# A change to a kernel

A Trainium2 kernel in raw Bass. Each change is traced through the code before it is run; then its result is given, and at the end why.

## The inputs

From the reference program:

~~~python
kernel_name = 'mk_macaron_d1_jaxref_r4_24a286'
~~~

The reference program's inputs, by name, type and shape:

~~~text
L0_attn_x: float32 [2, 2048, 256]
L0_attn_Wq: float32 [256, 256]
L0_attn_bq: float32 [256]
L0_attn_Wk: float32 [256, 256]
L0_attn_bk: float32 [256]
L0_attn_Wv: float32 [256, 256]
L0_attn_bv: float32 [256]
L0_attn_Wo: float32 [256, 256]
L0_attn_bo: float32 [256]
L0_ffn_gate_w: float32 [16, 256]
L0_ffn_Wg: float32 [16, 512, 256]
L0_ffn_Wu: float32 [16, 512, 256]
L0_ffn_Wd: float32 [16, 256, 512]
L0_ffn_Ws_g: float32 [512, 256]
L0_ffn_Ws_u: float32 [512, 256]
L0_ffn_Ws_d: float32 [256, 512]
~~~

## The kernel

This version passes the check below. Parts that the changes do not touch are left out, as marked.

~~~python
from contextlib import ExitStack
import numpy as np
B, S, D = 2, 2048, 256
N = B * S
P = 128
NT = N // P
TPB = S // P
NQ = NT // 4
E, F = 16, 512
CAP = S * 2 // E
H, HD = 16, 16
VW = HD + 1
DC = D // P
FC = F // P
ROW = D + E
WQ = 16
EPS = 1e-5
# ... lines 18 to 24 stand in the diff
BIASED = 62
TURNED = 16
NBITS = 30
# ... lines 28 to 32 left out
class Signal:
    def __init__(self, sem, by):
        self.sem, self.by, self.base, self.total = sem, by, 0, 0
    def part(self, ins, amount):
        ins.then_inc(self.sem, amount)
        self.total += amount
    def done(self, ins):
        self.part(ins, self.by)
    def bump(self, eng):
# ... lines 42 to 48 stand in the diff
class Steps:
    def __init__(self, sem, names):
        self.sem, self.names, self.K = sem, names, len(names)
        self.at = {n: k for k, n in enumerate(names)}
# ... lines 53 to 57 left out
    def wait(self, eng, name, i, d=0):
        v = self.value(name, i, d)
        if isinstance(v, int) and v <= 0:
            return
        eng.wait_ge(self.sem, v)
    def done(self, ins, name):
        assert self.names[self.next] == name, (self.names[self.next], name)
        self.next = (self.next + 1) % self.K
        ins.then_inc(self.sem, 1)
    def skip(self, eng, i, names):
        first = self.at[names[0]]
        v = i * self.K + first
        if v > 0:
            eng.wait_ge(self.sem, v)
# ... lines 72 to 74 left out
        eng.sem_inc(self.sem, len(names))
# ... lines 76 to 82 left out
class Program:
    def __init__(self, nc, ins, out):
        import concourse.bass as bass
        from concourse import mybir
        self.nc, self.bass, self.ins, self.out = nc, bass, ins, out
# ... lines 88 to 90 left out
        def dram(name, shape):
            return nc.dram_tensor(name, shape, self.f32, kind="Internal").ap()
        self.x1 = dram("x_after_ffn1", [N, D])
# ... lines 94 to 96 left out
        self.shift = dram("shift", [B * H, 2, S])
    def counter(self, name, by=1):
        if name not in self.signals:
            self.signals[name] = Signal(self.own.sem(name), by)
        return self.signals[name]
    def region(self, st, name, size):
        at = self.nc.sbuf_base + -self.nc.sbuf_base % 32
        st.sb(name, [P, size // 4])
        assert self.nc.sbuf_base == at + size
        return lambda n_, shape, dt, off=0: self.nc.alloc_sbuf_tensor_at(
            f"{name}_{n_}_{self.nc.next_id()}", shape, dt, offset=at + off)
    def settle(self, eng):
        eng.sem_inc(self.settled, 1)
    def scope(self):
        st = ExitStack()
        nc = self.nc
        tag = f"{nc.next_id()}_"
        st.sb = lambda name, shape, dt=self.f32: st.enter_context(nc.sbuf_tensor(tag + name, shape, dt))
        st.ps = lambda name, shape, dt=self.f32: st.enter_context(nc.psum_tensor(tag + name, shape, dt))
        st.sem = lambda name: st.enter_context(nc.semaphore(tag + name))
        st.steps = lambda name, names: Steps(st.sem(name), names)
# ... lines 118 to 120 left out
    def load_stack(self, eng, dst, a, b, head, sem):
        tab, ds = self.head_rows(a, b), self.bass.ds
        for lo, n in ((0, 2 * HD), (2 * HD, HD)) if a == 0 else ((0, HD), (HD, 2 * HD)):
            eng.dma_start(dst[lo:lo + n, :].bitcast(self.f32), tab[0:n, ds(head - b * H, 1), :]).then_inc(sem, 16)
# ... lines 125 to 128 left out
    def load_constants(self, st):
        nc, ALU = self.nc, self.ALU
        self.ident = st.sb("ident", [P, P])
        self.tri = st.sb("tri", [P, P], self.bf16)
        self.ones = st.sb("ones", [P, P], self.bf16)
        self.ones32 = st.sb("ones32", [P, P])
        G = P // WQ
        route = st.sb("route", [P, P + G + 8 + 1 + B * E + P])
# ... lines 137 to 141 left out
        self.same_expert = route[:, P + G + 9 + B * E:]
        self.bits = st.sb("bits", [P, NBITS], self.i32)
        self.powers = st.sb("powers", [P, NBITS])
# ... lines 145 to 154 stand in the diff
            s_in, s_id, s_gate, s_cast = self.own.sem("in"), self.own.sem("ident_in"), self.own.sem("gate_in"), self.own.sem("cast")
            @blk.sync
            def _(sp):
                def load_x(q):
                    self.counter(f"x{q}", 16).done(sp.dma_start(self.first_x[:, q, :, :], self.ins["x"].rearrange("(q t p) d -> q p t d", t=4, p=P)[q]))
                load_x(0)
                sp.dma_start(self.ident[:, :], self.ins["c_ident"]).then_inc(s_id, 16)
                sp.dma_start(raw[:, :], self.ins["c_masks"]).then_inc(s_in, 16)
                sp.dma_start(self.bits[:, :], self.ins["c_bits"]).then_inc(s_in, 16)
                sp.dma_start(gate[:, :, :], self.ins["gate_wT"].rearrange("(c p) e -> p c e", p=P)).then_inc(s_gate, 16)
                sp.dma_start(route[:, :], self.ins["c_route"]).then_inc(s_id, 16)
                for q in range(1, EARLY):
# ... lines 167 to 169 left out
            def _(g):
                for tt in range(TPB):
                    g.memset(self.tile_of[:, tt, :], float(tt))
            @blk.vector
            def _(dve):
                dve.memset(self.ones32[:, :], 1.0)
                dve.memset(self.eps[:, :], EPS)
                dve.memset(self.gate[:, :, :].bitcast(self.f32), 0.0).then_inc(s_cast, 1)
                dve.wait_ge(s_in, 32)
                for k, m in enumerate((self.tri, self.ones)):
                    dve.tensor_copy(m[:, :], raw[:, k * P:(k + 1) * P])
# ... lines 181 to 183 left out
                at = 3 * 2 * E
                dve.tensor_copy(self.gate[:, :, at:at + E], gate[:, :, :]).then_inc(s_cast, 1)
                dve.wait_ge(s_cast, 2)
# ... lines 187 to 193 stand in the diff
        KN = 6
        with self.scope() as t, nc.Block() as blk:
            KB = 1024
            region = lambda name, size: self.region(t, name, size)
            base = nc.sbuf_base + -nc.sbuf_base % 32
            assert base == self.stage_at
            weights_at = [region("weights0", 24 * KB)]
            raw = [t.sb("raw_g", [P, DC, F]), t.sb("raw_u", [P, DC, F])]
            columns_at = [region(f"columns{h}", 32 * KB) for h in range(2)]
            raw.append(t.sb("raw_d", [P, FC, D]))
            assert nc.sbuf_base == base + XQ_AT
            hidden_at = region("hidden", 32 * KB)
            weights_at.append(region("weights1", 24 * KB))
            XT = [columns_at[h]("XT", [P, J, DC, W], f32r) for h in range(2)]
            wts = [weights_at[k]("wts", [P, 6, DC * F], f32r) for k in range(2)]
            xn_all = weights_at[0]("xn", [P, KN, 4, D], f32)
            hT = [hidden_at(f"hT{h}", [P, 2, FC, W], f32r, 16 * KB * h) for h in range(2)]
            xq_all = hidden_at("xq", [P, J, 4, D], f32)
            gl, hf = t.sb("gl", [P, 2, W]), t.sb("hf", [P, 2, W])
            eo = t.sb("eo", [P, 2, 4, D])
# ... lines 214 to 218 left out
            st6, mv = t.sb("st6", [P, 2, 4, 6]), t.sb("mv", [P, 2, 4, 2])
            std, rstd, shift = (t.sb(n_, [P, 2, 4]) for n_ in ("std", "rstd", "shift"))
# ... lines 221 to 233 left out
            pG, pU = (lambda b: pGU[:, b, :]), (lambda b: pGU[:, 2 + b, :])
# ... lines 235 to 238 left out
            def xq(q):
                return held(q) if ready else (self.first_x if q < first else xq_all)[:, q, :, :]
            def xn(q):
# ... lines 242 to 249 left out
            s_x = [sig(f"x{q}", 16) for q in range(J)]
# ... lines 251 to 254 left out
            s_so = [sig(f"shared_out{k}", 16) for k in range(2)]
            s_rows = [sig(f"gathered{k}", 64) for k in range(2)]
            s_sc = [sig(f"scattered{k}", 64) for k in range(2)]
            s_lg, s_lgT = sig("pe_lg"), sig("act_lgT")
            s_LT, s_L, s_turned, s_T, s_G, s_U, s_D, s_tot, s_rpe = (sig("pe_" + n_) for n_ in
                ("LT", "L", "rows", "T", "G", "U", "D", "tot", "route"))
            s_std, s_xn, s_xh, s_ex, s_gelu, s_hh, s_wh = (sig("act_" + n_) for n_ in
                ("std", "xn", "xh", "ex", "gelu", "hh", "wh"))
            s_st6, s_mv, s_rstd, s_shift, s_xl, s_soft, s_rowed, s_mul, s_hl, s_ev, s_wl, s_wt, s_dif, s_cnt, s_v, s_go, s_hot, s_idx = (
# ... lines 264 to 270 left out
            TE = TPB * E
# ... lines 272 to 277 left out
            hi, lo = t.sb("hi", [P, B * TE], bf16), t.sb("lo", [P, B * TE], bf16)
# ... lines 279 to 405 left out
            tv, xv, ov = quads(self.table[:, 0:D]), quads(x), quads(out)
# ... lines 407 to 413 left out
            def _(sp):
                def load_x(q):
                    s_x[q].done(sp.dma_start(xq(q), xv[q]))
                def load_weight(e, w):
                    s_wl.wait(sp, 3 * (e - 1) + w + 1)
                    s_raw[w].done(sp.dma_start(raw[w][:, :, :], expert_src[w][e]))
                def load_residual(d):
                    s_so[d % 2].wait(sp, d // 2)
# ... lines 422 to 433 left out
                for w in range(3):
                    s_wls.wait(sp, w + 1)
                    s_raw[w].done(sp.dma_start(raw[w][:, :, :], expert_src[w][0]))
                with nc.allow_non_contiguous_dma(reason="64-byte rows"):
                    for b in range(B):
                        for j in range(4):
                            s_scores.part(sp.dma_start(self.table[:, D:ROW].rearrange("(b j t p) e -> b j p t e", b=B, t=4, p=P)[b][j],
# ... lines 441 to 444 left out
                    load_weight(1, w)
                for d in range(4, J):
                    load_residual(d)
# ... lines 448 to 457 stand in the diff
                    if q >= ready:
                        t_.wait_ge(*s_xn.at(q - ready + 1))
# ... lines 460 to 465 left out
                    for j in range(4):
                        for c in range(DC):
                            m = t_.transpose(pT(q, c)[:, j * P:(j + 1) * P], xn(q)[:, j, c * P:(c + 1) * P], self.ident[:, :])
                    s_LT.done(m)
                def logits(q):
                    t_.wait_ge(*s_xl.at(2 * (q + 1)))
                    b, r = q // 4, q % 4
                    for c in range(DC):
# ... lines 474 to 490 left out
                def gu(s, f, hook={}):
                    i = s - 1
                    n, k, col = 4 * i + f, slot(i), column(i)
                    if f == 0:
# ... lines 495 to 497 left out
                        else:
                            s_wl.wait(t_, 3 * (i - J) + 2)
# ... lines 500 to 509 left out
                def rows_down(d, q, c, to):
                    k = slot(d)
                    rows_ = slice(q * P, (q + 1) * P)
                    return self.product3(t_, to, hT[0][:, d % 2, c, rows_], hT[1][:, d % 2, c, rows_],
                                         weight(k, 2, 0)[:, c, :], weight(k, 2, 1)[:, c, :], c == 0, c == FC - 1)
                def down(s, h, hook={}):
                    d = s - 2
                    if h == 0:
# ... lines 518 to 520 left out
                        else:
                            s_wl.wait(t_, 3 * (d - J) + 3)
# ... lines 523 to 532 left out
                def last_down(d):
                    t_.wait_ge(*s_hl.at(4 * d + FC - 1))
                    s_wl.wait(t_, 3 * (d - J) + 3)
# ... lines 536 to 544 left out
                def turn(item, c):
                    if c == 0:
                        s_rows[item % 2].wait(t_, (item - J) // 2 + 1)
                    if item > J:
                        s_xl.wait(t_, 2 * (item - 1) + c + 1)
# ... lines 550 to 579 left out
                for s in range(J + 1, NI + 2):
                    if s <= NI:
                        gu(s, 0)
                        gu(s, 1)
                    if s < NI:
                        turn(s, 0)
                        turn(s, 1)
                    if s > NI:
                        last_down(NI - 1)
                    elif s > J + 1:
                        down(s, 0)
                        down(s, 1)
# ... lines 592 to 597 stand in the diff
                    n = q - ready
                    a.wait_ge(*s_mv.at(n + 1))
                    s_rstd.wait(a, n - 1)
                    s_std.done(a.activation(std[:, n % 2, :], mv[:, n % 2, :, 1], ACT.Sqrt, bias=self.eps[:, :]))
                def normalize(q):
                    n = q - ready
                    a.wait_ge(*s_shift.at(n + 1))
                    if ready:
# ... lines 606 to 609 left out
                    for j in range(4):
                        m = a.activation(xn(q)[:, j, :], xq(q)[:, j, :], ACT.Identity, bias=shift[:, n % 2, j:j + 1],
                                         scale=rstd[:, n % 2, j:j + 1])
                    s_xn.done(m)
                def columns(q):
                    a.wait_ge(*s_LT.at(q + 1))
                    for c in range(DC):
                        s_xh.done(a.activation(XT[0][:, q, c, :], pT(q, c), ACT.Copy))
                def gathered(item):
                    s_U.wait(a, 4 * (item - 1))
                    for c in range(DC):
                        s_T.wait(a, 2 * (item - J) + c + 1)
# ... lines 622 to 630 left out
                def hidden(s, f):
# ... lines 632 to 637 left out
                    if f == 0:
                        s_D.wait(a, 2 * (i - 1))
                    s_hh.done(a.activation(hT[0][:, i % 2, f, :], hf[:, f % 2, :], ACT.Copy))
                def split(item, w):
                    s_raw[w].wait(a, item - J + 2)
# ... lines 643 to 646 left out
                    elif w < 2:
                        s_U.wait(a, 4 * (item - 1))
                    else:
                        s_D.wait(a, 2 * (item - 1))
# ... lines 651 to 682 left out
                a.wait_ge(*s_xn.at(J - ready))
                for s in range(1, NI + 1):
                    if s == J + 1:
                        gathered(J)
                    if J < s < NI:
# ... lines 688 to 692 left out
                        split(J, s - 1)
                    if J < s < NI:
                        gathered(s)
# ... lines 696 to 701 stand in the diff
                    n = q - ready
                    if not ready:
                        v.wait_ge(*s_x[q].at(1))
                    s_mv.wait(v, n - 1)
                    for j in range(4):
                        m = v.bn_stats(st6[:, n % 2, j, :], xq(q)[:, j, :])
                    s_st6.done(m)
                    v.wait_ge(*s_st6.at(n + 1))
                    s_std.wait(v, n - 1)
                    s_shift.wait(v, n - 1)
                    self.settle(v)
                    for j in range(4):
                        m = v.bn_aggr(mv[:, n % 2, j, :], st6[:, n % 2, j, :])
                    s_mv.done(m)
                def scale(q):
                    n = q - ready
                    v.wait_ge(*s_std.at(n + 1))
                    s_xn.wait(v, n - 1)
                    s_rstd.done(v.reciprocal(rstd[:, n % 2, :], std[:, n % 2, :]))
                    v.wait_ge(*s_rstd.at(n + 1))
                    s_shift.done(v.scalar_tensor_tensor(shift[:, n % 2, :], mv[:, n % 2, :, 0], -1.0, rstd[:, n % 2, :],
                                                        ALU.mult, ALU.mult))
                def low_columns(q):
                    for c in range(DC):
                        v.wait_ge(*s_xh.at(2 * q + c + 1))
                        s_xl.done(v.tensor_tensor(XT[1][:, q, c, :], pT(q, c), XT[0][:, q, c, :].bitcast(f32), ALU.subtract))
# ... lines 728 to 775 left out
                def gathered(item):
                    for c in range(DC):
                        v.wait_ge(*s_xh.at(2 * item + c + 1))
                        s_xl.done(v.tensor_tensor(XT[1][:, column(item), c, :], turned(c),
                                                  XT[0][:, column(item), c, :].bitcast(f32), ALU.subtract))
                def evacuate(s, h):
                    d = s - 2
                    k = d % 2
                    if h == 0:
                        if d < J:
                            v.wait_ge(*s_res[k].at(d // 2 + 1))
                        else:
                            s_so[k].wait(v, J // 2)
                            s_sc[k].wait(v, (d - J) // 2)
                            s_wt.wait(v, d - J + 1)
                    v.wait_ge(*s_D.at(2 * d + h + 1))
# ... lines 792 to 798 left out
                def evacuate_last(d):
                    k = d % 2
                    s_sc[k].wait(v, (d - J) // 2)
# ... lines 802 to 806 left out
                def gate_weights(item):
                    s_ev.wait(v, 2 * (item - 1))
                    col = xr[:, item % 2, :, :].rearrange("p q w -> p w q")[:, D + item - J:D + item - J + 1, :]
                    s_wt.done(v.tensor_copy(wt[:, item % 2, :].unsqueeze(1), col))
                def split(item, w):
                    s_wh.wait(v, 3 * (item - J + 1) + w + 1)
# ... lines 813 to 881 left out
                for s in range(J + 1, NI + 2):
# ... lines 883 to 889 left out
                    if s < NI:
                        gathered(s)
                        split(s, 1)
                    if s > NI:
                        evacuate_last(NI - 1)
# ... lines 895 to 897 left out
                    if s < NI:
                        gate_weights(s)
                        split(s, 2)
                    if s <= NI:
                        mul(s, 2)
# ... lines 903 to 908 stand in the diff
                    k, e = item % 2, item - J
                    if e >= 2:
                        s_T.wait(g, 2 * (e - 1))
                        s_wt.wait(g, e - 1)
                    self.settle(g)
                    rows_ = idx[:, e, :, :].rearrange("p b h -> p (b h)")
                    for q in range(4):
                        s_rows[k].part(g.indirect_dma_start(xr[:, k, q, :], None, self.table[:, :],
                                                            bass.IndirectOffsetOnAxis(rows_[:, q:q + 1], 0)), 16)
                def scatter(item):
                    k, e = item % 2, item - J
                    if e == 0:
                        for n_ in range(2):
                            s_so[n_].wait(g, J // 2)
                    else:
                        s_sc[1 - k].wait(g, (e - 1) // 2 + 1)
                    rows_ = idx[:, e, :, :].rearrange("p b h -> p (b h)")
                    for q in range(4):
                        if item == NI - 1:
                            g.wait_ge(*s_evq.at(q + 1))
                            self.settle(g)
# ... lines 930 to 937 stand in the diff
                        s_wh.done(g.tensor_copy(weight(1, w, 0), raw[w][:, :, :]))
                    s_wh.wait(g, w + 1)
                    n = weight(1, w, 0).shape[1] // 2
                    for half in range(2):
                        part = slice(half * n, (half + 1) * n)
                        m = g.tensor_tensor(weight(1, w, 1)[:, part, :], raw[w][:, part, :], weight(1, w, 0)[:, part, :].bitcast(f32),
                                            ALU.subtract)
                    s_wls.done(m)
                for q in range(ready, J):
                    if ready:
                        split_shared(q - ready)
                    g.wait_ge(*s_xn.at(q - ready + 1))
                    if not ready and q >= KN:
                        s_stored[q % KN].wait(g, 1)
                    s_stored[ring(q)].done(g.dma_start(tv[q], xn(q)))
                    if not ready and 3 <= q <= 5:
# ... lines 954 to 966 left out
                for s in range(J + 1, NI + 2):
                    if J + 1 < s + 1 < NI and s > J:
# ... lines 969 to 971 left out
        for made in self.signals.values():
            made.base = made.total
    def projections(self, st, x):
        nc, ALU, ACT, bass, AX = self.nc, self.ALU, self.ACT, self.bass, self.AX
# ... lines 976 to 992 stand in the diff
            half = [both[:, :, h, :, :] for h in range(2)]
            squares = t.sb("squares", [P, 6, W], bf16)
            norm, top = t.sb("norm", [P, J // 2]), t.sb("top", [P, 1])
            best, prod = t.sb("best", [1, 2]), t.sb("prod", [1, 1])
            zero, warm = self.sq_at("zero", [B * H, 512], f32), t.sb("warm", [1, 1])
            pX = t.ps("pX", [P, DC, W])
            pQ = t.ps("pQ", [P, 3, W])
# ... lines 1000 to 1014 stand in the diff
            s_clear = self.s_clear
            xv = x.rearrange("(q t p) d -> q p t d", t=4, p=P)
            @blk.sync
# ... lines 1018 to 1024 stand in the diff
                        sp.wait_ge(*s_lo.at(n + 1))
                    else:
                        sp.wait_ge(*s_last.at(n - POOL_LOW + 1))
                    bb, cc = q // (J // B), q % (J // B)
# ... lines 1029 to 1036 stand in the diff
                        load(k + 1)
                    part = slice(k * W, (k + 1) * W)
                    s_trig[min(k, 1)].done(sp.dma_start(trig[:, :, part], self.ins["c_rope"][:, :, part]))
                sp.wait_ge(*s_clear.at(1))
                s_zero.done(sp.dma_start(self.shift.rearrange("h c (k s) -> h (c k) s", s=512),
                                         zero[:, :].unsqueeze(1).to_broadcast([B * H, 2 * S // 512, 512])))
                load(3)
                for q in range(J):
                    if q + 4 < J:
                        load(q + 4)
                    for half_ in range(2):
                        store(2 * q + half_)
                        if (q, half_) in HEAD_AFTER:
                            hh = HEAD_AFTER.index((q, half_))
                            sp.wait_ge(*s_clear.at(3))
                            sp.wait_ge(*s_zero.at(1))
# ... lines 1053 to 1055 left out
            def _(t_):
                def turn(q):
                    t_.wait_ge(*s_xn.at(q + 1))
                    for c in range(DC):
                        s_xl.wait(t_, 2 * (q - 1) + c + 1)
                        for j in range(4):
                            m = t_.transpose(pX[:, c, j * P:(j + 1) * P], xn[:, q % 2, j, c * P:(c + 1) * P], self.ident[:, :])
                        s_T.done(m)
# ... lines 1064 to 1070 stand in the diff
                        m = self.product3(t_, pQ[:, n % 3, :], w[0][:, c, cols], w[1][:, c, cols],
                                          xT[0][:, q % 2, c, :], xT[1][:, q % 2, c, :], c == 0, c == DC - 1)
# ... lines 1073 to 1079 stand in the diff
                            t_.matmul(pQ[:, 0, :], w[h][:, c, cols], xT[0][:, 0, c, :], start=(c, h) == (0, 0), stop=False)
                    for c in range(DC):
                        t_.wait_ge(*s_xl.at(c + 1))
                        m = t_.matmul(pQ[:, 0, :], w[0][:, c, cols], xT[1][:, 0, c, :], start=False, stop=c == DC - 1)
                    s_Q.done(m)
                def values(q):
                    for r in range(2):
                        s_ve.wait(t_, 2 * (q - 1) + r + 1)
                        for j in range(2):
                            tok = slice((2 * r + j) * P, (2 * r + j + 1) * P)
                            for c in range(DC):
                                m = self.product3(t_, pV[:, r, j, :], xT[0][:, q % 2, c, tok], xT[1][:, q % 2, c, tok],
                                                  w[0][:, c, 2 * D:], w[1][:, c, 2 * D:], c == 0, c == DC - 1)
                        s_V.done(m)
                def norms(q):
                    t_.wait_ge(*s_sq.at(4 * (q + 1)))
                    s_norm.wait(t_, q // 2)
                    for a_ in range(2):
                        at = 64 * a_ + 32 * (q % 2)
# ... lines 1099 to 1106 stand in the diff
                        m = t_.transpose(pX[:, c, j * P:(j + 1) * P], xn[:, 0, j, c * P:(c + 1) * P], self.ident[:, :])
                        if j == 3:
                            s_T.done(m)
# ... lines 1110 to 1123 left out
                norms(J - 1)
                t_.wait_ge(*s_top.at(1))
                s_tt.done(t_.transpose(pN[0:1, 0:P], top[:, :], self.ident[:, :]))
# ... lines 1127 to 1141 stand in the diff
                def columns(q):
                    s_V.wait(a, 2 * (q - 1))
                    for c in range(DC):
                        a.wait_ge(*s_T.at(2 * q + c + 1))
                        s_xh.done(a.activation(xT[0][:, q % 2, c, :], pX[:, c, :], ACT.Copy))
                def square(n):
                    a.wait_ge(*s_turn.at(n + 1))
                    s_N.wait(a, (n - 6) // 4 + 1)
                    a.wait_ge(*s_c.at(1))
                    s_sq.done(a.activation(squares[:, n % 6, :], pQ[:, n % 3, :], ACT.Square, bias=bias[:, n % 4:n % 4 + 1]))
                def high(n):
                    a.wait_ge(*(s_y.at(n + 1) if n < 2 * J - 1 else s_last_y.at(1)))
                    self.s_rows[n % KS].wait(a, n // KS)
                    s_hi.done(a.activation(half[0][:, n % KS, :, :], turns[n % 3][:, 0:2, :], ACT.Copy))
                def value(q):
                    for r in range(2):
                        a.wait_ge(*s_V.at(2 * q + r + 1))
                        dst = self.vres[:, 4 * q + 2 * r:4 * q + 2 * r + 2, 0:H * VW].rearrange("p t (h w) -> p t h w", w=VW)
                        a.wait_ge(*s_clear.at(2))
# ... lines 1161 to 1170 stand in the diff
                    square(4 * q + 1)
                    if q >= 1:
                        high(2 * q - 1)
                    if q + 2 < J:
                        deviation(q + 2)
                    if q + 1 < J:
                        columns(q + 1)
# ... lines 1178 to 1182 left out
                    value(q)
                high(2 * J - 1)
                a.activation(warm[:, :], self.eps[0:1, :], ACT.Exp)
# ... lines 1186 to 1211 stand in the diff
                    for c in range(DC):
                        v.wait_ge(*s_xh.at(2 * q + c + 1))
                        s_xl.done(v.tensor_tensor(xT[1][:, q % 2, c, :], pX[:, c, :], xT[0][:, q % 2, c, :].bitcast(f32), ALU.subtract))
                def rotate(n):
                    q, u, k = n // 4, n % 2, n // 2 % 3
                    v.wait_ge(*s_Q.at(n + 1))
                    v.wait_ge(*s_c.at(1))
                    if n < 4 * (S // W):
                        v.wait_ge(*(s_trig[1].at(S // W - 1) if q else s_trig[0].at(1)))
                    s_lo.wait(v, n // 2 - 2)
                    at = (q % (J // B)) * W
                    for to, cs in ((u, 0), (3 - u, 1)):
                        m = v.scalar_tensor_tensor(turns[k][:, to, :], pQ[:, n % 3, :], bias[:, n % 4:n % 4 + 1],
                                                   trig[:, cs, at:at + W], ALU.add, ALU.mult)
                    s_turn.done(m)
                def largest(q):
                    v.wait_ge(*s_N.at(q + 1))
                    s_norm.done(v.tensor_reduce(norm[:, q // 2:q // 2 + 1], pN[:, :], AX.X, ALU.max))
                s_set.done(v.memset(head_of[:, :], 0.0))
# ... lines 1231 to 1241 stand in the diff
                    if q + 2 < J:
                        statistics(q + 2)
                        scale(q + 2)
                    if q + 1 < J:
                        low_columns(q + 1)
# ... lines 1247 to 1250 left out
                def low(n):
                    v.wait_ge(*s_hi.at(n + 1))
                    s_last.done(v.tensor_tensor(half[1][:, n % KS, :, :], turns[n % 3][:, 0:2, :],
                                                half[0][:, n % KS, :, :].bitcast(f32), ALU.subtract))
                k = (2 * J - 1) % 3
                s_turn.wait(v, 4 * J)
                v.tensor_tensor(turns[k][:, 0, :], turns[k][:, 0, :], turns[k][:, 2, :], ALU.subtract)
                s_last_y.done(v.tensor_tensor(turns[k][:, 1, :], turns[k][:, 1, :], turns[k][:, 3, :], ALU.add))
# ... lines 1259 to 1264 left out
                s_flag.done(v.tensor_reduce(best[:, :], pN[0:1, 0:P].rearrange("p (a h) -> p a h", a=2), AX.X, ALU.max))
                v.wait_ge(*s_flag.at(1))
                s_flag.done(v.tensor_tensor(prod[:, :], best[:, 0:1], best[:, 1:2], ALU.mult))
                v.wait_ge(*s_flag.at(2))
                s_flag.done(v.tensor_scalar(self.unsafe[:, :], prod[:, :], SAFE_NORMS, None, ALU.is_gt))
                low(POOL_LOW + 2)
# ... lines 1271 to 1280 stand in the diff
                s_clear.done(g.memset(heads[:, :, :, HD:HD + 1], 1.0))
                s_clear.done(g.memset(self.sk[:, 0, :, :].bitcast(f32), 1.0))
                def turned(n):
                    k = n % 3
                    g.wait_ge(*s_turn.at(2 * (n + 1)))
                    g.tensor_tensor(turns[k][:, 0, :], turns[k][:, 0, :], turns[k][:, 2, :], ALU.subtract)
                    s_y.done(g.tensor_tensor(turns[k][:, 1, :], turns[k][:, 1, :], turns[k][:, 3, :], ALU.add))
                def low(n):
                    g.wait_ge(*s_hi.at(n + 1))
                    s_lo.done(g.tensor_tensor(half[1][:, n % KS, :, :], turns[n % 3][:, 0:2, :],
                                              half[0][:, n % KS, :, :].bitcast(f32), ALU.subtract))
# ... lines 1292 to 1295 left out
    def load_projection_weights(self, sp):
        s_w = self.counter("proj_w", 16)
        s_w.done(sp.dma_start(self.qkv_raw[:, :, 0:2 * D], self.ins["WqkT"].rearrange("(c p) f -> p c f", p=P)))
        s_w.done(sp.dma_start(self.qkv_raw[:, :, 2 * D:], self.ins["WvT"].rearrange("(c p) f -> p c f", p=P)))
    def exact_shift(self):
        nc, ALU, ACT, bass, AX = self.nc, self.ALU, self.ACT, self.bass, self.AX
        KR, NEG = 3 * HD, -1e30
        OFF = S - P
        with self.scope() as t, nc.Block() as blk:
# ... lines 1305 to 1316 left out
            s_ld, s_st, s_go = self.own.sem("load"), self.own.sem("store"), self.own.sem("go")
            s_mask, s_ident, s_again = self.own.sem("mask"), self.own.sem("ident"), self.own.sem("again")
# ... lines 1319 to 1328 left out
            def _(sp):
                def run(sp):
# ... lines 1331 to 1334 left out
                    def head(b, h):
# ... lines 1336 to 1338 left out
                        dve_h.wait(sp, "lo", h)
# ... lines 1340 to 1343 left out
                    for h in range(4):
                        sp.dma_start(self.shift_rows(0, h), self.shift[h]).then_inc(s_again, 16)
# ... lines 1346 to 1348 left out
            def _(g):
# ... lines 1350 to 1356 left out
            def _(v):
# ... lines 1358 to 1381 left out
            def _(t_):
                def run(t_):
                    t_.wait_ge(s_mask, 2)
                    t_.wait_ge(s_ident, 1)
                    def head(b, h):
                        with t_.Fori(0, TPB) as q:
                            dve_t.wait(t_, "query", h * TPB + q)
# ... lines 1389 to 1394 left out
                        dve_t.wait(t_, "max", h * TPB + (TPB - 1))
# ... lines 1396 to 1398 left out
    def load_head(self, sp, g, hh, cols, loaded):
        k, pair, base = g % 2, hh // 2, 64 * (hh % 2)
# ... lines 1401 to 1411 left out
        at = 64 * (hh % 2) + 3 * HD
# ... lines 1413 to 1415 left out
    def attention(self, x, out):
        nc, ALU, ACT, bass = self.nc, self.ALU, self.ACT, self.bass
        f32, f32r, sig = self.f32, self.f32r, self.counter
# ... lines 1419 to 1424 left out
        with self.scope() as t, nc.Block() as blk:
# ... lines 1426 to 1432 left out
            st6, mv = t.sb("st6", [P, 4, 6]), t.sb("mv", [P, 4, 2])
            var, half_var, root, square, shift = (t.sb(n_, [P, 4]) for n_ in ("var", "half_var", "root", "square", "shift"))
            seed = t.sb("seed", [P, 4], self.i32)
            wo = [t.sb(f"wo{h}", [P, DC, D], f32r) for h in range(2)]
            bias, bias_v = t.sb("bias", [P, D]), t.sb("bias_v", [P, DC])
            turned_at = self.region(t, "turned", 4 * 1024)
            yT = [turned_at(f"yT{h}", [P, 512], f32r, 2048 * h) for h in range(2)]
            raw = turned_at("raw", [P, DC, D], f32)
# ... lines 1441 to 1476 left out
            first = {j: min(n for n, i_ in enumerate(items) if i_[0] == j) for j in range(len(blocks))}
# ... lines 1478 to 1544 left out
            s_w, s_b = sig("attn_w", 16), sig("attn_bias", 16)
# ... lines 1546 to 1554 left out
            s_copy, s_rs, s_y, s_yq, s_free, s_yT, s_wh, s_xb = (sig("attn_dve_" + n_) for n_ in
# ... lines 1556 to 1560 left out
            def _(sp):
# ... lines 1562 to 1604 left out
            def _(t_):
# ... lines 1606 to 1659 left out
                def project(m_, c, r):
                    t_.wait_ge(*s_wh.at(2))
                    k, n_ = split_no[m_, c], place[m_, c, r]
# ... lines 1663 to 1666 left out
                    else:
                        s_free.wait(t_, n_)
# ... lines 1669 to 1689 left out
            def _(a):
# ... lines 1691 to 1704 left out
            def _(g):
# ... lines 1706 to 1718 left out
            def _(v):
                blocks_of = lambda a_: a_.rearrange("p (k d) -> p k d", d=2 * HD)
                flat = lambda a_: a_.rearrange("p k d -> p (k d)")
                def turn(j, part=slice(0, 512)):
                    v.wait_ge(*s_O.at(final[j] + 1))
                    s_y.wait(v, j)
# ... lines 1725 to 1739 left out
                def split(m, c, part=slice(0, 512), again=0):
# ... lines 1741 to 1744 left out
                    v.wait_ge(*s_y.at(last_of(m, c) + 1 + again))
# ... lines 1746 to 1756 left out
                def add(m, c, r):
# ... lines 1758 to 1769 left out
                def statistics(m):
                    v.wait_ge(*s_free.at(place[m, 1, 1] + 1))
                    for j in range(4):
                        i = v.bn_stats(st6[:, j, :], mine_of(m)[:, j, :])
                    link(i)
                    self.settle(v)
                    for j in range(4):
                        i = v.bn_aggr(mv[:, j, :], st6[:, j, :])
                    link(i)
# ... lines 1779 to 1793 left out
                for n in range(NW):
# ... lines 1795 to 1800 left out
                    if n == 60:
                        v.wait_ge(*s_w.at(1))
                        s_wh.done(v.tensor_copy(wo[0][:, :, :], raw[:, :, :]))
                        v.wait_ge(*s_wh.at(1))
# ... lines 1805 to 1825 left out
    def attn(self, x, out):
        sig = self.counter
        with self.scope() as st:
            assert nc_at(self.nc) == self.stage_at
            self.sq_at, self.sk_at = (self.region(st, n_, 32 * 1024) for n_ in ("sq", "sk"))
            self.sq = self.sq_at("rows", [P, 2, 2, S], self.f32r)
            self.sk = self.sk_at("rows", [P, 2, 2, S], self.f32r)
            self.s_clear = sig("pool_clear")
            self.vres = st.sb("vres", [P, NT, H * VW + 16])
            self.rows_at = self.region(st, "rows", 32 * 1024)
            assert nc_at(self.nc) == self.stage_at + XQ_AT + 32 * 1024
            self.unsafe = st.sb("unsafe", [1, 1], self.i32)
# ... lines 1838 to 1840 left out
            self.projections(st, x)
            self.exact_shift()
            self.attention(x, out)
def build(nc, ins, out):
    prog = Program(nc, ins, out)
# ... lines 1846 to 1852 stand in the diff
    a = {k: np.asarray(v) for k, v in inputs.items()}
    p = np.arange(P)
    same = (p[:, None] % E == p[None, :] % E) & (p[:, None] // (P // B) == p[None, :] // (P // B))
    masks = np.concatenate([p[:, None] <= p[None, :], np.ones((P, P))], 1).astype(np.float32)
# ... lines 1857 to 1864 left out
    by_half = lambda w: w.reshape(H, 2, HF, -1).transpose(1, 2, 0, 3).reshape(D, -1)
# ... lines 1866 to 1883 left out
def kernel(**inputs):
# ... lines 1885 to 1889 left out
    ins = {n: nc.dram_tensor(n, a.shape, mybir.dt.from_np(a.dtype), kind="ExternalInput").ap()
# ... lines 1891 to 1895 left out
~~~

## The check

Each version is built for the chip and then run in the instruction-level simulator with its race detector on. The run must end, and the outputs must be finite and agree with the reference within bounds. A version can fail by a data race, a semaphore race, a deadlock, NaN or inf, wrong values, a read of memory that it has not written, or a refusal by the build. The simulator fills memory that was never written with NaN and refuses most reads of bytes that still belong to an earlier tile.

## Change 1, to the kernel above

~~~diff
--- before.py
+++ after.py
@@ -18,7 +18,8 @@
 SAFE_NORMS = 14000.0
 XQ_AT = 100 * 1024
 EARLY = 2
-WARM = 32
+WARM = 64
+LEAD_AT = 16 * 1024
 QKV_AT = 216 * 1024
 AHEAD, READY = 4, 5
 LOADS = 30
@@ -42,7 +43,7 @@
         eng.sem_inc(self.sem, self.by)
         self.total += self.by
     def at(self, n):
-        return self.sem, self.base + n * self.by
+        return self.sem, self.base + int(n * self.by)
     def wait(self, eng, n):
         if n > 0:
             eng.wait_ge(*self.at(n))
@@ -145,10 +146,14 @@
         self.gate = st.sb("gate", [P, DC, 7 * 2 * E], self.f32r)
         self.eps = st.sb("eps", [P, 1])
         self.tile_of = st.sb("tile_of", [P, TPB, E], self.bf16)
+        self.lead = st.sb("lead", [P, 2, 4])
         self.settled = st.sem("settled")
         self.stage_at = nc.sbuf_base + -nc.sbuf_base % 32
         self.first_x = nc.alloc_sbuf_tensor_at("first_x", [P, EARLY, 4, D], self.f32, offset=self.stage_at + XQ_AT)
         self.xn_ahead = nc.alloc_sbuf_tensor_at("xn_ahead", [P, AHEAD, 4, D], self.f32, offset=self.stage_at)
+        self.lead_w = [nc.alloc_sbuf_tensor_at(f"lead_w{h}", [P, DC, 3 * D], self.f32r, offset=self.stage_at + LEAD_AT + h * DC * 3 * D * 4)
+                       for h in range(2)]
+        self.lead_x = nc.alloc_sbuf_tensor_at("lead_x", [P, 4, D], self.f32, offset=self.stage_at + LEAD_AT + 2 * DC * 3 * D * 4)
         self.qkv_raw = nc.alloc_sbuf_tensor_at("qkv_raw", [P, DC, 3 * D], self.f32, offset=QKV_AT)
         with self.scope() as t, nc.Block() as blk:
             raw, gate = t.sb("raw", [P, 2 * P]), t.sb("gate_raw", [P, DC, E])
@@ -187,7 +192,7 @@
                 dve.tensor_tensor(self.gate[:, :, at + E:at + 2 * E], gate[:, :, :], self.gate[:, :, at:at + E].bitcast(self.f32),
                                   ALU.subtract).then_inc(s_cast, 1)
                 dve.wait_ge(s_cast, 3)
-    def ffn(self, x, out, first=0, ready=0, following=None):
+    def ffn(self, x, out, first=0, ready=0, lead=False):
         nc, ALU, ACT, AX, bass = self.nc, self.ALU, self.ACT, self.AX, self.bass
         f32, f32r, bf16 = self.f32, self.f32r, self.bf16
         J, NI, W = NQ, NQ + E, 4 * P
@@ -448,10 +453,15 @@
                 for e in range(2, E):
                     for w in range(3):
                         load_weight(e, w)
-                if following:
-                    following(sp)
+                if lead:
+                    self.load_projection_weights(sp)
+                    s_wl.wait(sp, 3 * E)
+                    for k in range(2):
+                        s_so[k].wait(sp, J // 2 + 1)
+                    self.counter("proj_x_first", 16).done(sp.dma_start(self.lead_x[:, :, :], ov[0]))
                 for k in range(2):
-                    s_sc[k].wait(sp, E // 2)
+                    s_sc[k].wait(sp, E // 2 - k / 2)
+                    s_so[k].wait(sp, J // 2 + 1)
             @blk.tensor
             def _(t_):
                 def turn_x(q):
@@ -592,6 +602,10 @@
                     if s <= NI:
                         gu(s, 2)
                         gu(s, 3)
+                if lead:
+                    for _ in range(WARM):
+                        t_.matmul(pG(0)[:, 0:TPB * E], self.ones[:, :], self.tile_of[:, :, :].rearrange("p t e -> p (t e)"),
+                                  start=True, stop=True)
             @blk.scalar
             def _(a):
                 def deviation(q):
@@ -696,6 +710,13 @@
                         split(s, 2)
                     hidden(s, 2)
                     hidden(s, 3)
+                if lead:
+                    s_D.wait(a, 2 * (NI - 1))
+                    s_wl.wait(a, 3 * E)
+                    self.counter("proj_w", 16).wait(a, 2)
+                    s_wh.done(a.activation(self.lead_w[0][:, :, :], self.qkv_raw[:, :, :], ACT.Copy))
+                    s_mv.wait(a, J + 1)
+                    s_std.done(a.activation(std[:, J % 2, :], mv[:, J % 2, :, 1], ACT.Sqrt, bias=self.eps[:, :]))
             @blk.vector
             def _(v):
                 def statistics(q):
@@ -903,6 +924,28 @@
                         mul(s, 3)
                         low(s, 2)
                         low(s, 3)
+                if lead:
+                    self.counter("proj_w", 16).wait(v, 2)
+                    s_wh.wait(v, 3 * (E + 1) + 1)
+                    s_wl.done(v.tensor_tensor(self.lead_w[1][:, :, :], self.qkv_raw[:, :, :], self.lead_w[0][:, :, :].bitcast(f32),
+                                              ALU.subtract))
+                    self.counter("proj_x_first", 16).wait(v, 1)
+                    s_mv.wait(v, J)
+                    for j in range(4):
+                        m = v.bn_stats(st6[:, J % 2, j, :], self.lead_x[:, j, :])
+                    s_st6.done(m)
+                    s_st6.wait(v, J + 1)
+                    s_std.wait(v, J)
+                    self.settle(v)
+                    for j in range(4):
+                        m = v.bn_aggr(mv[:, J % 2, j, :], st6[:, J % 2, j, :])
+                    s_mv.done(m)
+                    s_std.wait(v, J + 1)
+                    s_rstd.done(v.reciprocal(self.lead[:, 0, :], std[:, J % 2, :]))
+                    s_rstd.wait(v, J + 1)
+                    s_shift.done(v.scalar_tensor_tensor(self.lead[:, 1, :], mv[:, J % 2, :, 0], -1.0, self.lead[:, 0, :],
+                                                        ALU.mult, ALU.mult))
+                    s_shift.wait(v, J + 1)
             @blk.gpsimd
             def _(g):
                 def gather(item):
@@ -930,8 +973,12 @@
                         elif q % 2 == 0:
                             g.wait_ge(*s_ev.at(2 * item + q // 2 + 1))
                             self.settle(g)
-                        s_sc[k].part(g.indirect_dma_start(out, bass.IndirectOffsetOnAxis(rows_[:, q:q + 1], 0), eo[:, k, q, :],
-                                                          None, compute_op=ALU.add), 16)
+                        sent = g.indirect_dma_start(out, bass.IndirectOffsetOnAxis(rows_[:, q:q + 1], 0), eo[:, k, q, :],
+                                                    None, compute_op=ALU.add)
+                        if item == NI - 1 and q < 2:
+                            s_so[q].done(sent)
+                        else:
+                            s_sc[k].part(sent, 16)
                 def split_shared(w):
                     if ready:
                         s_raw[w].wait(g, 1)
@@ -976,17 +1023,19 @@
         f32, f32r, bf16, sig = self.f32, self.f32r, self.bf16, self.counter
         J, W, KS = NQ, 4 * P, ROWS_RING
         with self.scope() as t, nc.Block() as blk:
-            w = [t.sb(f"w{h}", [P, DC, 3 * D], f32r) for h in range(2)]
-            raw = self.qkv_raw
+            w = self.lead_w
             trig = t.sb("trig", [P, 2, S])
             bias = t.sb("bias", [P, 4])
             head_of = t.sb("head_of", [P, 32], bf16)
-            xq = t.sb("xq", [P, 3, 4, D])
+            xq_ring = t.sb("xq", [P, 2, 4, D])
+            xq = lambda q: xq_ring[:, q % 3 - 1, :, :] if q % 3 else self.lead_x[:, :, :]
             xn = t.sb("xn", [P, 2, 4, D])
             st6, mv = t.sb("st6", [P, 2, 4, 6]), t.sb("mv", [P, 2, 4, 2])
             std, rstd, shift = (t.sb(n_, [P, 2, 4]) for n_ in ("std", "rstd", "shift"))
+            rstd_of = lambda q: rstd[:, q % 2, :] if q else self.lead[:, 0, :]
+            shift_of = lambda q: shift[:, q % 2, :] if q else self.lead[:, 1, :]
             xT = [self.sk_at(f"xT{h}", [P, 2, DC, W], f32r, (16 + 8 * h) * 1024) for h in range(2)]
-            turn_pair = self.sq_at("turns", [P, 2, 4, W], f32, 16 * 1024)
+            turn_pair = t.sb("turn_pair", [P, 2, 4, W])
             turn_last = t.sb("turns", [P, 4, W])
             turns = [turn_pair[:, 0, :, :], turn_pair[:, 1, :, :], turn_last[:, :, :]]
             both = self.rows_at("halves", [P, KS, 2, 2, W], f32r)
@@ -1000,15 +1049,14 @@
             pV = t.ps("pV", [P, 2, 2, D])
             pN = t.ps("pN", [P, W])
             s_x = [sig(f"proj_x{k}", 16) for k in range(3)]
-            s_w, s_c, s_zero = sig("proj_w", 16), sig("proj_const", 16), sig("proj_zero", 16)
+            s_c, s_zero = sig("proj_const", 16), sig("proj_zero", 16)
             s_n0 = sig("proj_act_first")
-            s_x0 = [sig(f"proj_x_first{j}", 16) for j in range(2)]
             s_trig = [sig("proj_trig_first", 16), sig("proj_trig", 16)]
             s_T, s_Q, s_V, s_N, s_tt = (sig("proj_pe_" + n_) for n_ in ("T", "Q", "V", "N", "top"))
             s_std, s_xn, s_xh, s_sq, s_hi, s_ve = (sig("proj_act_" + n_) for n_ in ("std", "xn", "xh", "sq", "hi", "v"))
             s_set, s_st6, s_mv, s_rstd, s_shift, s_xl, s_turn, s_norm, s_top, s_flag = (
                 sig("proj_dve_" + n_) for n_ in ("set", "stats", "mv", "rstd", "shift", "xl", "turn", "norm", "top", "flag"))
-            s_wh, s_wl, s_y, s_lo = (sig("proj_pool_" + n_) for n_ in ("wh", "wl", "y", "lo"))
+            s_y, s_lo = (sig("proj_pool_" + n_) for n_ in ("y", "lo"))
             s_last, s_last_y = sig("proj_dve_lo"), sig("proj_dve_y")
             POOL_LOW = 2 * J - 3
             HEAD_AFTER = ((4, 0), (4, 1), (5, 0), (5, 1))
@@ -1018,7 +1066,7 @@
             def _(sp):
                 def load(q):
                     s_xn.wait(sp, q - 2)
-                    s_x[q % 3].done(sp.dma_start(xq[:, q % 3, :, :], xv[q]))
+                    s_x[q % 3].done(sp.dma_start(xq(q), xv[q]))
                 def store(n):
                     q, a_ = n // 2, n % 2
                     if n < POOL_LOW:
@@ -1029,8 +1077,6 @@
                     dst = self.qk[a_].rearrange("(b n p) s -> b p n s", n=4, b=B)[bb]
                     from_ = both[:, n % KS, :, :, :].rearrange("p h u w -> p (h u) w").bitcast(f32)
                     self.s_rows[n % KS].done(sp.dma_start(dst[:, :, cc * W:(cc + 1) * W], from_))
-                for j in range(2):
-                    s_x0[j].done(sp.dma_start(xq[:, 0, 2 * j:2 * j + 2, :], xv[0][:, 2 * j:2 * j + 2, :]))
                 s_c.done(sp.dma_start(bias[:, :], self.ins["b_rows"]))
                 for k in range(S // W):
                     if k < 2:
@@ -1064,7 +1110,6 @@
                 def rows(n):
                     q, k = n // 4, n % 4
                     t_.wait_ge(*s_xl.at(2 * (q + 1)))
-                    t_.wait_ge(*s_wl.at(1))
                     s_sq.wait(t_, n - 2)
                     for c in range(DC):
                         cols = slice(k * P, (k + 1) * P)
@@ -1073,7 +1118,6 @@
                     s_Q.done(m)
                 def first_rows():
                     cols = slice(0, P)
-                    t_.wait_ge(*s_wl.at(1))
                     for c in range(DC):
                         t_.wait_ge(*s_xh.at(c + 1))
                         for h in range(2):
@@ -1099,8 +1143,6 @@
                         for u in range(2):
                             m = t_.matmul(pN[at:at + 32, :], head_of[:, :], squares[:, (4 * q + 2 * a_ + u) % 6, :], start=u == 0, stop=u == 1)
                     s_N.done(m)
-                for _ in range(WARM):
-                    t_.matmul(pN[:, 0:TPB * E], self.ones[:, :], self.tile_of[:, :, :].rearrange("p t e -> p (t e)"), start=True, stop=True)
                 for j in range(4):
                     t_.wait_ge(*(s_n0.at(j + 1) if j < 3 else s_xn.at(1)))
                     for c in range(DC):
@@ -1127,15 +1169,15 @@
             @blk.scalar
             def _(a):
                 def deviation(q):
-                    a.wait_ge(*s_mv.at(q + 1))
-                    s_rstd.wait(a, q - 1)
+                    a.wait_ge(*s_mv.at(q))
+                    s_rstd.wait(a, q - 2)
                     s_std.done(a.activation(std[:, q % 2, :], mv[:, q % 2, :, 1], ACT.Sqrt, bias=self.eps[:, :]))
                 def normalize(q):
-                    a.wait_ge(*s_shift.at(q + 1))
+                    s_shift.wait(a, q)
                     s_T.wait(a, 2 * (q - 1))
                     for j in range(4):
-                        m = a.activation(xn[:, q % 2, j, :], xq[:, q % 3, j, :], ACT.Identity, bias=shift[:, q % 2, j:j + 1],
-                                         scale=rstd[:, q % 2, j:j + 1])
+                        m = a.activation(xn[:, q % 2, j, :], xq(q)[:, j, :], ACT.Identity, bias=shift_of(q)[:, j:j + 1],
+                                         scale=rstd_of(q)[:, j:j + 1])
                         if q == 0 and j < 3:
                             s_n0.done(m)
                     s_xn.done(m)
@@ -1161,10 +1203,9 @@
                         for j in range(2):
                             m = a.activation(dst[:, j, :, 0:HD], pV[:, r, j, :].rearrange("p (h w) -> p h w", w=HD), ACT.Copy)
                         s_ve.done(m)
-                deviation(0)
                 normalize(0)
+                columns(0)
                 deviation(1)
-                columns(0)
                 normalize(1)
                 for q in range(J):
                     square(4 * q)
@@ -1186,26 +1227,23 @@
             @blk.vector
             def _(v):
                 def statistics(q):
-                    if q > 0:
-                        s_x[q % 3].wait(v, q // 3 + (q % 3 > 0))
-                    s_mv.wait(v, q - 1)
+                    s_x[q % 3].wait(v, q // 3 + (q % 3 > 0))
+                    s_mv.wait(v, q - 2)
                     for j in range(4):
-                        if q == 0:
-                            v.wait_ge(*s_x0[j // 2].at(1))
-                        m = v.bn_stats(st6[:, q % 2, j, :], xq[:, q % 3, j, :])
+                        m = v.bn_stats(st6[:, q % 2, j, :], xq(q)[:, j, :])
                     s_st6.done(m)
-                    v.wait_ge(*s_st6.at(q + 1))
-                    s_std.wait(v, q - 1)
-                    s_shift.wait(v, q - 1)
+                    v.wait_ge(*s_st6.at(q))
+                    s_std.wait(v, q - 2)
+                    s_shift.wait(v, q - 2)
                     self.settle(v)
                     for j in range(4):
                         m = v.bn_aggr(mv[:, q % 2, j, :], st6[:, q % 2, j, :])
                     s_mv.done(m)
                 def scale(q):
-                    v.wait_ge(*s_std.at(q + 1))
+                    v.wait_ge(*s_std.at(q))
                     s_xn.wait(v, q - 1)
                     s_rstd.done(v.reciprocal(rstd[:, q % 2, :], std[:, q % 2, :]))
-                    v.wait_ge(*s_rstd.at(q + 1))
+                    v.wait_ge(*s_rstd.at(q))
                     s_shift.done(v.scalar_tensor_tensor(shift[:, q % 2, :], mv[:, q % 2, :, 0], -1.0, rstd[:, q % 2, :],
                                                         ALU.mult, ALU.mult))
                 def low_columns(q):
@@ -1231,11 +1269,9 @@
                 v.wait_ge(*s_set.at(1))
                 with nc.allow_low_precision(reason="zeros and ones"):
                     s_set.done(v.tensor_reduce(head_of[:, 0:H], self.ident[:, :].rearrange("p (w h) -> p h w", h=H), AX.X, ALU.add))
-                statistics(0)
-                scale(0)
+                low_columns(0)
                 statistics(1)
                 scale(1)
-                low_columns(0)
                 for q in range(J):
                     rotate(4 * q)
                     rotate(4 * q + 1)
@@ -1271,10 +1307,6 @@
                 v.wait_ge(*s_flag.at(3))
             @blk.gpsimd
             def _(g):
-                g.wait_ge(*s_w.at(0))
-                s_wh.done(g.tensor_copy(w[0][:, :, :], raw[:, :, :]))
-                g.wait_ge(*s_wh.at(1))
-                s_wl.done(g.tensor_tensor(w[1][:, :, :], raw[:, :, :], w[0][:, :, :].bitcast(f32), ALU.subtract))
                 s_clear.done(g.memset(zero[:, :], 0.0))
                 g.memset(self.vres[:, :, H * VW:], 0.0)
                 heads = self.vres[:, :, 0:H * VW].rearrange("p t (h w) -> p t h w", w=VW)
@@ -1846,7 +1878,7 @@
     with prog.scope() as st:
         prog.own, prog.signals = st, {}
         prog.load_constants(st)
-        prog.ffn(ins["x"], prog.x1, first=EARLY, following=prog.load_projection_weights)
+        prog.ffn(ins["x"], prog.x1, first=EARLY, lead=True)
         prog.attn(prog.x1, prog.x2)
         prog.ffn(prog.x2, out, ready=READY)
 def layout(inputs):
~~~

### Trace

1. Hunks in order.
   - Constants: `WARM` 32→64, `LEAD_AT`=16K. `at` wraps its product in `int`.
   - Constants block: adds `lead` (32 B), `lead_w[0..1]` and `lead_x` at fixed addresses.
   - `ffn`: `following` becomes `lead`. SP loads the projection weights, then x1 quad 0, and its final waits change. PE gains 64 warm matmuls into `pG(0)`. ACT and DVE gain the weight split and the quad-0 statistics. The last scatter sends q=0,1 to `s_so[q]`.
   - `projections`: `w`, quad-0 x, rstd and shift come from the lead buffers. `xq` becomes a 2-slot ring. `turn_pair` moves to its own tile. Counts for mv, std, rstd and shift drop by one. `s_w`, `s_wh`, `s_wl`, `s_x0`, the Pool split and the PE warm-up go.
   - `build`: passes `lead=True`.

2. Addresses, relative to `stage_at`. One weight half is 2·768·4 = 6 KiB, so `lead_w[0]` is 16–22K, `lead_w[1]` is 22–28K and `lead_x` is 28–32K. In ffn, `weights0` is 0–24K, `raw_g` 24–28K, `raw_u` 28–32K and `columns0` starts at 32K. The overlaps are therefore the end of `weights0`, all of `raw_g` and all of `raw_u`. `first_x` (100K) and `xn_ahead` (0–16K) are not touched.

3. Is `weights0` still being read when ACT writes `lead_w[0]`? J=8, NI=24. Shared weights use slot 1 (`weight(1, w, 0)`), and `split` for w=2 waits `s_D` at 2·(item−1), meaning item−2 is finished, so slots alternate. Item 8 is in slot 0, item 22 in slot 0, item 23 in slot 1. ACT waits `s_D` at 2·(NI−1)=46, which is items 0..22 down, so slot 0 is dead. `s_wl` at 48 adds that all low halves are written.

4. `lead_w[1]` covers `raw_g`. DVE waits `s_wh` at 3·17+1=52. Shared splits give 3 and routed splits 48, making 51; the lead activation is the 52nd. That activation followed `s_D` 46 and `s_wl` 48, so every raw read is over. `proj_w` at 2 is 32, the full total of both loads, so no partial count can pass.

5. `lead_x` covers `raw_u`. SP waits `s_wl` at 48 before its load; DVE splits follow ACT's `s_wh`, so both readers of the routed loads in `raw_u` are done, item 23 included.

6. Does the load of `ov[0]` see all adds? Quad 0 is tokens 0..511 of batch 0. `rows_` flattens `(b h)`, so q=0,1 are batch 0 and q=2,3 batch 1. Item 23's q=0,1 raise `s_so[0]` and `s_so[1]` to 5·16=80, which SP awaits. Before issuing item 23, Pool waited `s_sc[0]` at 15−1=14, 14//2+1=8, so item 22 landed; item 22's scatter waited for item 21, and so on back. Shared outputs landed before e=0 through `s_so` at 4. The q=2,3 scatters may be in flight, on batch 1 rows only. These are disjoint bytes. A race would need the detector to take the scatter as touching the whole of `out`; nothing printed shows that.

7. Final counts. `s_sc[1]` receives 7·64+2·16=480. SP waits `E // 2 - k / 2` = 7.5, and `int(7.5*64)`=480. `s_sc[0]` is `int(8.0*64)`=512, with 8·64 sent. Both are reachable integers. Other waits on `s_sc[1]` ask at most 7 (448), reached before the last item. Waits on `s_so` at 4 precede the fifth increment, since DVE's are for d≤22. Bases become totals (80, 480, 512), and the second ffn, which takes the same scatter branch, repeats the pattern.

8. Quad-0 statistics. Slot J%2=0 was last used by n=6. `s_mv.wait(v, J)` closes `st6` reuse. `s_std.wait(v, J)` closes ACT's read of `mv`. The printed `statistics` also waits for the earlier shift, and here that wait is missing. Is n=6's shift read of `mv` unordered with the new `bn_aggr`? ACT's later normalisations waited on `s_shift`, PE waited on `s_xn`, and DVE later waited on PE results, so the order is carried. ACT's write of `std` slot 0 follows the same `s_shift` evidence. After that, std J+1, rstd J+1 and shift J+1 are each waited; for rstd, which DVE writes and then reads itself, the Trainium skill's VectorE page says that the DRAIN alone does not make such a read safe.

9. Warm matmuls. Shapes are [128,128] by [128,256], bf16, inside one bank. `pG(0)` was last read for item 23, f=2; `last_down` needs `s_hl` for f=0..2 of item 23, which follows those reads. The targets of `last_down` are in omitted lines, so whether they share this bank is not shown.

10. Block edge. The last DVE wait is `s_shift` at J+1. The Trainium skill's tensor and PSUM pages give VectorE a strict FIFO, so the earlier `lead_w[1]` write is covered. `lead_w[0]` is covered by `s_wh` 52 and ACT's sqrt by `s_std`. The removed PE waits on `s_wl` are thus replaced by the block end. ACT writes `lead_w[0]` as f32r with Copy; DVE writes the residual as f32r. Both are SBUF operands and legal.

11. Attention overlaps. `sq` sits at 0–32K. `zero` uses 0–2K. `turns` formerly held 16–32K of it until the end of projections, so the head loads issued during that time already had to avoid that half; lead buffers occupy exactly 16–32K. `memset` on `sk[:, 0]` is another region. `turns` is now a separate 16 KiB tile; removed are `w` 12 KiB and 4 KiB of `xq`, net zero. Only the 32 B of `lead` remain as growth.

12. Ring. `xq(q)`: q=1→slot 0, 2→slot 1, 3→`lead_x`, 4→slot 0. `load(3)` waits `s_xn` at 1, after normalize(0); `load(4)` waits 2. `s_x[0]` first increments at q=3, and the wait is 3//3+0=1; q=6 gives 2; q=1 and 2 give 1; q=7 on ring 1 gives 3, after loads 1, 4, 7.

13. Counts. `statistics(1)` makes mv=1; `deviation(1)` waits 1. At q=3, std waits rstd 1 (q=1, same slot), and stats waits mv, std and shift at 1. At q=7 these are 5, which is q=5. `s_xn` still counts q=0, and `scale` waits q−1, covering q−2. All match.

14. Cycles? ACT: normalize(0), columns(0), deviation(1). PE transposes on `s_n0`/`s_xn`; DVE low_columns(0) needs only `s_xh`, then statistics(1) feeds deviation(1). No cycle. In ffn, SP's x load needs the last scatter, DVE's evacuation comes before its lead code, and ACT's last wait needs only DVE's aggregate. No cycle there either.

15. Weighing. No fault is shown. The riskiest access is the x1 quad-0 read beside the last batch-1 scatters, closed by `s_so[k].wait(sp, J // 2 + 1)` and the disjoint rows. Remaining doubt lies in the omitted `last_down` banks and in how finely indirect DMAs are tracked. The forecast is a pass.

Verdict before the run: it passes the check (chance of passing: 77 in 100).

### Result

The version passed the check.

## Why change 1 passed

A near version failed with a data race:

~~~text
RaceCondition: Single-core race (core 0)
READ(lead_w0_52) without proper synchronization with prior op WRITE(lead_w0_52) which is Activation instruction #336, but this READ is only synchronized with Activation instructions through #335.
Prior Instruction I-4327 : ACT Activation wait:S[49_proj_w]>=32 out=[dt.float32r@lead_w0_52_set:[[1536, 128], [1, 1536]]] in=[dt.float32@qkv_raw_55_set:[[1536, 128], [1, 1536]], 0, 1, 0] func=ActivationFunctionType.Copy  update:S[49_act_wh]++1
[cut]
~~~

From that version to this one:

~~~diff
--- before.py
+++ after.py
@@ -927,5 +927,5 @@
                 if lead:
                     self.counter("proj_w", 16).wait(v, 2)
-                    s_wh.wait(v, 3 * E + 1)
+                    s_wh.wait(v, 3 * (E + 1) + 1)
                     s_wl.done(v.tensor_tensor(self.lead_w[1][:, :, :], self.qkv_raw[:, :, :], self.lead_w[0][:, :, :].bitcast(f32),
                                               ALU.subtract))
~~~

The easiest place to break is the new weight split across two engines. ACT rounds the projection weights into `self.lead_w[0]`, and DVE reads that tile back to form `self.lead_w[1]`. DVE's `proj_w` wait covers only `qkv_raw`, so `s_wh` must order the read.

`s_wh` already carries the FFN splits. The shared expert gives 3 increments and the 16 routed experts give 48, so the lead activation is number 3 + 48 + 1 = 52. `s_wh.wait(v, 3 * (E + 1) + 1)` asks for exactly 52.

The near version asked for `3 * E + 1` = 49. Item 23's first split already meets that count (3 + 45 + 1), so the wait leaves out the lead activation. The message names that pair: the READ of `lead_w0` against ACT's Copy, Activation #336, which does `act_wh++1`, with the reader synchronized only through #335. That it reached #335 rather than an earlier instruction is likely due to DVE's other waits on ACT.

The rule comes from the message and the code: a cross-engine read must be ordered after the producing write, and a wait that earlier increments of the same semaphore can complete does not do that. Reuse of the old bytes is held on ACT's side by `s_D.wait(a, 2 * (NI - 1))` = 46 and `s_wl.wait(a, 3 * E)` = 48.

The trace in hindsight. The forecast was right. Step 4 decided it: it counted 3 + 48 = 51 earlier increments and made the lead activation the 52nd, the very count that the near version missed.



Step 3 inferred the alternating weight slots without the left-out `slot`. Step 9 left the banks of `last_down` open, and step 11 inferred which half the head loads avoid without the body of `load_head`. Step 10 took completion of the `lead_w[1]` write from a FIFO queue plus a later wait. The pass settles, for the simulator only, that neither the bank doubt nor the indirect-DMA tracking doubt of step 15 is reported as a race. Behaviour on a chip: not run.

To carry over. When an extra producer is appended to a semaphore that already counts a loop's work, sum every earlier increment, the shared expert's included, and check that the new reader's wait equals that sum plus one.
